# A change to a kernel

A Trainium2 kernel in raw Bass. Each change is traced through the code before it is run; then its result is given, and at the end why.

## The inputs

From the reference program:

~~~python
kernel_name = 'mk_flamingo_gated_d4_seqx_r8_20a6da'
~~~

The reference program's inputs, by name, type and shape:

~~~text
x: float32 [4, 256, 256]
ctx_1024: float32 [4, 256, 128]
fside_BxS2xS2_0: float32 [4, 256, 256]
g_xattn: float32 [4]
g_ffn: float32 [4]
L0_xattn_Wq: float32 [128, 128]
L0_xattn_bq: float32 [128]
L0_xattn_Wk: float32 [128, 128]
L0_xattn_bk: float32 [128]
L0_ffn_gate_W_packed: int32 [2048, 128]
L0_ffn_gate_scales: float32 [2048, 8]
L0_ffn_up_W_packed: int32 [2048, 128]
L0_ffn_up_scales: float32 [2048, 8]
L0_ffn_down_W_packed: int32 [256, 1024]
L0_ffn_down_scales: float32 [256, 64]
L1_ffn_Wr: float32 [16, 256]
L1_ffn_bias: float32 [16]
L1_ffn_Wg: float32 [16, 256, 128]
L1_ffn_Wu: float32 [16, 256, 128]
L1_ffn_Wd: float32 [16, 128, 256]
L1_ffn_sWg: float32 [256, 128]
L1_ffn_sWu: float32 [256, 128]
L1_ffn_sWd: float32 [128, 256]
L2_xattn_Wq: float32 [256, 256]
L2_xattn_bq: float32 [256]
L2_xattn_Wk: float32 [128, 256]
L2_xattn_bk: float32 [256]
L2_xattn_Wv: float32 [128, 256]
L2_xattn_bv: float32 [256]
L2_xattn_Wkv_dca: float32 [128, 512]
L2_xattn_bkv_dca: float32 [512]
L2_xattn_qn_w: float32 [16]
L2_xattn_qn_b: float32 [16]
L2_xattn_kn_w: float32 [16]
L2_xattn_kn_b: float32 [16]
L2_xattn_kn_dca_w: float32 [16]
L2_xattn_kn_dca_b: float32 [16]
L2_xattn_Wo: float32 [256, 256]
L2_xattn_bo: float32 [256]
L2_ffn_ln_w: float32 [256]
L2_ffn_ln_b: float32 [256]
L2_ffn_W1: float32 [1024, 256]
L2_ffn_b1: float32 [1024]
L2_ffn_W2: float32 [256, 1024]
L2_ffn_b2: float32 [256]
L3_xattn_in_proj_w: float32 [256, 128]
L3_xattn_conv_w: float32 [256, 1, 4]
L3_xattn_conv_b: float32 [256]
L3_xattn_x_proj_w: float32 [40, 256]
L3_xattn_dt_proj_w: float32 [256, 8]
L3_xattn_dt_proj_b: float32 [256]
L3_xattn_A_log: float32 [256, 16]
L3_xattn_D: float32 [256]
L3_ffn_gate_w: float32 [8, 256]
L3_ffn_gate_proj: float32 [8, 176, 256]
L3_ffn_up_proj: float32 [8, 176, 256]
L3_ffn_down_proj: float32 [8, 256, 176]
~~~

## The kernel

This version passes the check below. Parts that the changes do not touch are left out, as marked.

~~~python
from contextlib import ExitStack
import concourse.bass as bass
from concourse import mybir
P = 128
B, S, D, C = 4, 256, 256, 128
T = B * S
NT = T // P
KD = D // P
HALF = T // 2
TPH = HALF // P
LN_EPS = 1e-5
ROUND = 12582912.0
ALU = mybir.AluOpType
ACT = mybir.ActivationFunctionType
AX = mybir.AxisListType
# ... lines 16 to 25 left out
        self.eng, self.sem, self.n = eng, sem, 0
    def mark(self, ins):
        ins.then_inc(self.sem, 1)
        self.n += 1
    def settle(self):
        self.eng.wait_ge(self.sem, self.n)
    def link(self, ins):
        self.mark(ins)
        self.settle()
def build(nc, a, out):
    with ExitStack() as ctx:
        def sb(name, shape, dt=F32):
            return ctx.enter_context(nc.sbuf_tensor(name, shape, dt))
        s_out = ctx.enter_context(nc.semaphore("out_stored"))
        held = []
        def sem(name):
            held.append(nc.alloc_semaphore(name=name))
            return held[-1]
# ... lines 44 to 49 left out
        ps = ctx.enter_context(nc.psum_tensor("ps", [P, 8, 512], F32))
# ... lines 51 to 53 left out
        hT = sb("hT", [P, KD, T])
        ctxT = sb("ctxT", [P, T])
# ... lines 56 to 70 left out
        regA = sb("regA", [P, 12288])
        g8 = sb("g8", [P, 8])
        rt3, rt7 = sb("rt3", [P, KD, 16]), sb("rt7", [P, KD, 8])
# ... lines 74 to 79 stand in the diff
        high = ExitStack()
        regC = high.enter_context(nc.sbuf_tensor("regC", [P, WORDS_C], F32, side="right"))
        class Arena:
            def __init__(self, *regs):
                self.regs = [[r, 0, r.shape[1]] for r in regs]
            def take(self, shape, dt=F32):
                n = 1
                for s in shape:
                    n *= s
                words = n if dt in (F32, I32, U32) else (n + 1) // 2
                words = (words + 7) // 8 * 8
                for r in self.regs:
                    if r[1] + words <= r[2]:
                        v = r[0][:, r[1]:r[1] + (n if dt in (F32, I32, U32) else n // 2)]
                        r[1] += words
                        break
                else:
                    raise ValueError(f"arena full for {shape}: {[(q[1], q[2]) for q in self.regs]}")
                if dt != F32:
                    v = v.bitcast(dt)
                if len(shape) > 1:
                    names = "abcde"[:len(shape)]
                    v = v.rearrange(f"p ({' '.join(names)}) -> p {' '.join(names)}",
                                    **{k: s for k, s in zip(names[1:], shape[1:])})
                return v
# ... lines 105 to 109 left out
        def norm_on_vector(dve, v, s_var, s_sd, s_h, interleave=False, src=x, dst=h):
# ... lines 111 to 129 left out
        def turn_on_tensor(pe, src, bank0, s_src, src_at, s_turned, dst_psum=None, idn=None, after=None):
# ... lines 131 to 141 left out
        def turned(bank, pt=None):
# ... lines 143 to 273 left out
        NST, DTR, TAPS = 16, 8, 4
# ... lines 275 to 277 left out
        cw = arS.take([KD, TAPS + 3])
# ... lines 279 to 288 left out
        def stage1():
# ... lines 290 to 328 left out
            with nc.Block("stage1") as block:
# ... lines 330 to 392 left out
                    def row(g, j):
                        hf, n = divmod(g, NST)
                        if g == 0:
                            pe.wait_ge(s_max, KD)
                        else:
                            pe.wait_ge((s_bu, s_hc)[j], g)
                        r = j * NST + n
                        nc.tensor.matmul(ps[:, 6 + j, :], selb[0:3 * NBC, r:r + 1].broadcast_to([3 * NBC, P]),
                                         bcs[0:3 * NBC, hf * HALF:(hf + 1) * HALF],
                                         start=True, stop=True).then_inc((s_b, s_c)[j], 1)
# ... lines 403 to 472 left out
                def _(dve):
# ... lines 474 to 530 left out
                    def scan_group(g):
# ... lines 532 to 546 left out
                        for k in range(KD):
                            ins = nc.vector.tensor_tensor(hc[:, g % 2, k, :], hs[:, k, :], ps[:, 7, :], ALU.mult)
# ... lines 549 to 836 left out
        s_w3, s_w7 = (ctx.enter_context(nc.semaphore(n)) for n in ("w3_loaded", "w7_loaded"))
        NE3, NE7, F7 = 16, 8, 176
        KD_SLOTS = 2 * T
        NC3 = NE3 + 1
        UW3, NB3 = 4 * P + D, (KD_SLOTS + NE3 * (P - 1)) // P
        W3 = regB[:, 0:NC3 * UW3]
# ... lines 843 to 914 left out
        def turn_w5(pe, wq5, s_wq, s_wqT):
# ... lines 916 to 921 left out
            for k in range(FF // P):
                for o in range(KD):
                    c0 = (k % 4) * D + o * P
# ... lines 925 to 927 left out
        def keep_w5(act, s_wqT):
            act.wait_ge(s_wqT, 1)
# ... lines 930 to 935 stand in the diff
            fsize = [min(P, F - i * P) for i in range(FT)]
            GU = 2 * F
            DOWN = KD * GU
            NG, NY = 4, 4
            NR = 2 * NT
            lg, ex = ar.take([NT, E]), ar.take([NT, E])
            top, idx, idf, wk = ar.take([NT, 8]), ar.take([NT, 8], U32), ar.take([NT, 2]), ar.take([NT, 2])
            col = ar.take([3, NT])
            oh = ar.take([2, NT, E])
            both = ar.take([NT, E], BF16)
# ... lines 946 to 959 left out
            xg = ar.take([NG, D])
# ... lines 961 to 964 left out
            yk = ar.take([2, NT, D])
# ... lines 966 to 971 stand in the diff
                 "var sd h hTp hT v lg ein exp hrow unit both rank tokr ohr inv eb rid "
                 "xTp xT gu sil itm iTp iT y yo x").split())
            s_got = [sem(f"{tag}_got{i}") for i in range(NG)]
            s_st = [sem(f"{tag}_stored{i}") for i in range(NY)]
# ... lines 976 to 990 stand in the diff
                    if store:
# ... lines 992 to 994 left out
                                         x[:, hf * TPH:(hf + 1) * TPH, :]).then_inc(s_out, 16)
# ... lines 996 to 1001 stand in the diff
                        if b >= NG:
                            pool.wait_ge(s_xTp, b - NG + 1)
                        nc.gpsimd.indirect_dma_start(xg[:, b % NG, :], None, h_rows,
                                                     bass.IndirectOffsetOnAxis(rowid[:, b:b + 1], 0)).then_inc(s_got[b % NG], 16)
# ... lines 1006 to 1015 left out
                def _(act):
# ... lines 1017 to 1036 left out
                    for i in range(NB + 1):
                        if i < NB:
                            keep_x(i)
                        if i >= 1:
# ... lines 1041 to 1047 stand in the diff
                    turn_on_tensor(pe, h, 2, s_h, lambda t: t + 1, s_hTp)
                    pe.wait_ge(s_hT, NT // 2)
# ... lines 1050 to 1057 left out
                    flat = both.rearrange("p t e -> p (t e)")
# ... lines 1059 to 1111 left out
                    for i in range(NB + NS + 3):
# ... lines 1113 to 1118 left out
                            gate_up(i - 1, at[i - 1])
                        if 2 <= i <= NB + NS + 1:
# ... lines 1121 to 1126 stand in the diff
                def _(dve):
                    v = Steps(dve, s_v)
                    norm_on_vector(dve, v, s_var, s_sd, s_h)
# ... lines 1130 to 1135 stand in the diff
                        v.link(nc.vector.tensor_tensor(lg, psl, bias[:, :].unsqueeze(1).broadcast_to([P, NT, E]), ALU.add))
                        v.link(nc.vector.tensor_reduce(col[:, 0, :], lg, AX.X, ALU.max))
                        nc.vector.tensor_tensor(lg, lg, over(col[:, 0, :]), ALU.subtract).then_inc(s_ein, 1)
# ... lines 1139 to 1191 left out
                    for k in range(2):
                        o = slice(k * NT, (k + 1) * NT)
                        ins = nc.vector.tensor_tensor(tokr[:, o, 1, :], ohb[:, o, :],
# ... lines 1195 to 1230 left out
                    for i in range(1, NB + NS + 3):
# ... lines 1232 to 1235 left out
                        if i >= 3:
                            if i - 3 < NB:
                                keep_rows(i - 3)
                            else:
# ... lines 1240 to 1246 stand in the diff
                        v.link(nc.vector.scalar_tensor_tensor(x[:, t, :], yk[:, 0, t, :], wk[:, t, 0:1], x[:, t, :],
                                                              ALU.mult, ALU.add))
# ... lines 1249 to 1326 stand in the diff
                            sp.wait_ge(s_lhc, g - 1)
                        for j in range(2):
                            sp.dma_start(rows_l[:, g % 2, j, :], bc_rows[j * NST + n, HALF:T].partition_broadcast(P)
# ... lines 1330 to 1377 stand in the diff
                        pool.wait_ge(s_lhc, g + 1)
                        if g >= 1:
                            pool.wait_ge(s_ly, 16 * g)
                        nc.gpsimd.dma_start(yssm[:, :, HALF:T], hcl[:, g % 2], accum_op=ALU.add).then_inc(s_ly, 16)
                    pool.wait_ge(s_ly, 16 * NLATE)
# ... lines 1383 to 1416 stand in the diff
                            act.wait_ge(s_pv, NH // 2 * (b - 1))
                        dst = (k4T, q4T, q4T)[i]
                        blks = slice(hf * NBLK // 2, (hf + 1) * NBLK // 2)
                        nc.scalar.copy(flat(dst[:, b % 2, blks]), flat(ps[:, 2 * hf:2 * hf + 2, :])).then_inc(s_Te, 1)
# ... lines 1421 to 1425 left out
                    def evacuate_values(j):
                        act.wait_ge(s_pv, j + 1)
                        if j >= 2:
                            act.wait_ge(s_pt, j - 1)
                        nc.scalar.copy(pvT[0:VW, j % 2, :], ps[0:VW, 6 + j % 2, :]).then_inc(s_pe, 1)
                    def late_decays(g):
# ... lines 1432 to 1438 stand in the diff
                            src = dt_late[:, k, :].rearrange("p (b l) -> p b l", b=2)[:, :, 1:S]
                            nc.scalar.activation(dAl[:, g % 2, k, :, 1:S], src, ACT.Exp,
                                                 scale=alog_late[:, k, n:n + 1]).then_inc(s_ldA, 1)
# ... lines 1442 to 1459 left out
                    for i in range(4):
                        act.wait_ge(s_oP, i + 1)
# ... lines 1462 to 1493 stand in the diff
                            for t in range(2):
                                c0 = (blk % 2) * S + t * P
                                m = nc.tensor.transpose(ps[:, blk // 2, c0:c0 + P],
                                                        flat(src[:, b % 2, t])[:, blk * P:(blk + 1) * P], ident[:, :])
                        m.then_inc(s_T, 1)
                    def maximum_scores(b, g):
# ... lines 1500 to 1502 left out
                        for i in range(4):
                            hd = h0 + i
# ... lines 1505 to 1509 left out
                    def prepare(b, slot):
# ... lines 1511 to 1519 left out
                        elif MAX0 <= slot < MAX0 + 8:
                            if slot == MAX0:
                                pe.wait_ge(s_Te, 6 * b + 4)
                            maximum_scores(b, slot - MAX0)
                        elif slot == TM:
                            pe.wait_ge(s_qm, b + 1)
# ... lines 1526 to 1531 stand in the diff
                            pe.wait_ge(s_p, n - 1)
                        r = slice(HC * (hd % 2), HC * (hd % 2) + KA)
# ... lines 1534 to 1537 left out
                        m.then_inc(s_s2, 1)
                    def values(n):
# ... lines 1540 to 1547 stand in the diff
                            m = nc.tensor.matmul(ps[0:VW, 6 + j % 2, (n % 2) * S:(n % 2 + 1) * S], vaug[:, 2 * b + kt, hd, :],
                                                 prob[:, n % 4, kt * S:(kt + 1) * S], start=kt == 0, stop=kt == 1)
                        if n % 2:
                            m.then_inc(s_pv, 1)
                    def turn_values(j):
                        pe.wait_ge(s_pe, j + 1)
                        for i in range(4):
# ... lines 1555 to 1562 stand in the diff
                            if b >= 0:
                                if n + 1 < NHB and slot + 1 < NH:
                                    scores(n + 1)
                                values(n)
                                if n >= 2 and n % 2 == 0:
# ... lines 1568 to 1577 stand in the diff
                        for k in range(KD):
                            m = nc.tensor.matmul(ps[:, 4 + t // 2, (t % 2) * D:(t % 2 + 1) * D], hT[:, k, t * P:(t + 1) * P],
                                                 wo[:, k, :], start=k == 0, stop=k == KD - 1)
                        if t % 2:
                            m.then_inc(s_fin, 1)
                @block.vector
# ... lines 1584 to 1624 stand in the diff
                        for src, pad, lo, his, s_done in (
                                (kview, kpad, HD, (0, 2 * HD), s_kp), (groups(q), qpad, 2 * HD, (0, HD), s_qp))[which:which + 1]:
                            dst = pad[:, b % 2].rearrange("p t g d -> p (t g) d").bitcast(F32R)
                            sv = src[:, 2 * b * NH:2 * (b + 1) * NH, :]
                            for c0 in his:
                                v.mark(nc.vector.tensor_copy(dst[:, :, c0:c0 + HD], sv))
                            v.settle()
                            nc.vector.tensor_tensor(dst[:, :, lo:lo + HD], sv, dst[:, :, 0:HD].bitcast(F32),
                                                    ALU.subtract).then_inc(s_done, 1)
                    def maxima(b, g):
# ... lines 1635 to 1637 left out
                        dst = nm[:, b % 2, t, h0:h0 + 4, :].rearrange("p (c j) d -> p j c d", j=2)
# ... lines 1639 to 1658 left out
                    def late_step(g, step):
                        wide = lambda j: rows_l[:, g % 2, j, :].unsqueeze(1).broadcast_to([P, KD, HALF])
# ... lines 1661 to 1675 left out
                        else:
# ... lines 1677 to 1687 stand in the diff
                            n = b * NH + slot
# ... lines 1689 to 1694 left out
                            if n in late_at:
# ... lines 1696 to 1702 stand in the diff
                            if b + 2 < B and step == 1:
                                affine_heads(b + 2)
                            if b + 2 < B and step == 2 and b >= 0:
                                dve.wait_ge(s_T, 3 * (b + 1))
                            if b + 2 < B and step in ((2, 3) if b >= 0 else (1,)):
# ... lines 1708 to 1713 stand in the diff
                        v.link(nc.vector.tensor_tensor(q[:, 2 * i:2 * i + 2, :], ps[:, 4 + i, :].rearrange("p (t n) -> p t n", t=2),
                                                       bo.unsqueeze(1).broadcast_to([P, 2, D]), ALU.add))
# ... lines 1716 to 1863 left out
        with (nc.sbuf_tensor("k4T", [P, 2, NBLK, S], F32R) as k4T,
              nc.sbuf_tensor("q4T", [P, 2, NBLK, S], F32R) as q4T,
              nc.sbuf_tensor("regD", [P, WORDS_B - 4 * NBLK * S], F32) as regD):
            stage4(k4T, q4T, regD)
        regB = low.enter_context(nc.sbuf_tensor("regB2", [P, WORDS_B], F32))
# ... lines 1869 to 1943 left out
~~~

## The check

Each version is built for the chip and then run in the instruction-level simulator with its race detector on. The run must end, and the outputs must be finite and agree with the reference within bounds. A version can fail by a data race, a semaphore race, a deadlock, NaN or inf, wrong values, a read of memory that it has not written, or a refusal by the build. The simulator fills memory that was never written with NaN and refuses most reads of bytes that still belong to an earlier tile.

## Change 1, to the kernel above

~~~diff
--- before.py
+++ after.py
@@ -74,6 +74,8 @@
         h_rows = nc.dram_tensor("h_rows", (T, D), F32).ap()
         y_rows = nc.dram_tensor("y_rows", (31 * P, D), F32).ap()
         bias3 = sb("bias3", [P, 16])
+        qn, kn, mask = sb("qn", [P, 2, 16]), sb("kn", [P, 2, 2, 16]), sb("mask4", [P, 2, 2])
+        bvc = sb("bvc", [P, 2, KD])
         WORDS_B = WORDS_C = 13056
         low = ExitStack()
         regB = low.enter_context(nc.sbuf_tensor("regB", [P, WORDS_B], F32))
@@ -930,6 +932,67 @@
             nc.scalar.copy(W1q[:, :, :], psb[:, 2:4, 0:FF])
             act.wait_ge(s_wqT, 2)
             nc.scalar.copy(W2q[:, :, :].rearrange("p (b k) n -> p b (k n)", b=2), psb[:, 4:6, 0:FF])
+        s_w4 = ctx.enter_context(nc.semaphore("w4_loaded"))
+        NH, HD, NDCA = 16, 16, 16
+        HPAD, EPS4 = 2 * HD, 1e-6
+        NMAIN = S - NDCA
+        NG4 = 2 * NH
+        kv = regC[:, 0:NT * D].rearrange("p (t n) -> p t n", t=NT)
+        HELD4 = 4688
+        REST_C = slice(NT * D, WORDS_C - HELD4)
+        held4 = Arena(regC[:, WORDS_C - HELD4:])
+        wkv4, bkv4 = held4.take([2, 2 * D]), held4.take([2, 2 * D])
+        wq4 = held4.take([3, D])
+        bq4 = wq4[:, 2, :]
+        wk4 = held4.take([2, D])
+        ctxm, ctxd = held4.take([B, P]), held4.take([B, P])
+        mean4 = held4.take([3, 3 * NH])
+        st4, dev4 = held4.take([2, NG4]), held4.take([B, NG4])
+        LOADS4 = 12 + 16
+        heads = lambda w: w.rearrange("p t (g d) -> p (t g) d", d=HD)
+        keys_of = lambda w: w.rearrange("p t (g d) -> p (t g) d", d=HPAD)[:, :, 0:HD]
+        def load_w4(sp):
+            row = lambda nm, n: a[nm].partition_broadcast(n)
+            for dst, src in ((wkv4[:, 0, :], a["q4_wkv"]), (wkv4[:, 1, :], a["q4_wdca"]), (wq4[:, 0:2, :], a["q4_wq"]),
+                             (bkv4[:, 0, :], row("q4_bkv", P)), (bkv4[0:NMAIN - P, 1, :], row("q4_bkv", NMAIN - P)),
+                             (bkv4[NMAIN - P:P, 1, :], row("q4_bdca", NDCA)), (bq4, row("q4_bq", P)),
+                             (mask[:, :, :], a["q4_mask"]), (qn[:, :, :], row("q4_qn", P)), (kn[:, 0], row("q4_kn", P)),
+                             (kn[0:NMAIN - P, 1], row("q4_kn", NMAIN - P)), (kn[NMAIN - P:P, 1], row("q4_kd", NDCA))):
+                sp.dma_start(dst, src).then_inc(s_w4, 16)
+        def load_bv4(sp):
+            for j, nm in enumerate(("q4_bkv", "q4_bdca")):
+                cols = a[nm].rearrange("(k g two d) -> two g d k", k=KD, two=2, d=HD)[1]
+                for g in range(P // HD):
+                    sp.dma_start(bvc[g * HD:(g + 1) * HD, j, :], cols[g]).then_inc(s_w4, 16)
+        def split_context(pool, s_ctx):
+            c = ctxT[:, :].rearrange("p (b two n) -> p b two n", two=2, n=P)[:, :, 1, :]
+            nc.gpsimd.tensor_copy(ctxm[:, :, 0:NMAIN - P], c[:, :, 0:NMAIN - P]).then_inc(s_ctx, 1)
+            nc.gpsimd.memset(ctxm[:, :, NMAIN - P:P], 0.0).then_inc(s_ctx, 1)
+            nc.gpsimd.memset(ctxd[:, :, 0:NMAIN - P], 0.0).then_inc(s_ctx, 1)
+            nc.gpsimd.tensor_copy(ctxd[:, :, NMAIN - P:P], c[:, :, NMAIN - P:P]).then_inc(s_ctx, 1)
+        def center_weights(dve, v, s_cw):
+            dve.wait_ge(s_w4, 16 * LOADS4)
+            parts = ((keys_of(wkv4), heads(wk4)), (keys_of(bkv4), keys_of(bkv4)), (heads(wq4), heads(wq4)))
+            for i, (w, _) in enumerate(parts):
+                v.mark(nc.vector.tensor_reduce(mean4[:, i, 0:w.shape[1]], w, AX.X, ALU.add))
+            v.settle()
+            for i, (w, _) in enumerate(parts):
+                m = mean4[:, i, 0:w.shape[1]]
+                v.mark(nc.vector.tensor_scalar(m, m, 1.0 / HD, None, ALU.mult))
+            v.settle()
+            for i, (w, dst) in enumerate(parts):
+                n = w.shape[1]
+                nc.vector.tensor_tensor(dst, w, mean4[:, i, 0:n].unsqueeze(2).broadcast_to([P, n, HD]),
+                                        ALU.subtract).then_inc(s_cw, 1)
+        def project_keys(pe, b, s_k4):
+            for j in range(2):
+                o = ps[:, 6 + b % 2, j * D:(j + 1) * D]
+                if j == 0:
+                    m = nc.tensor.matmul(o, ctxT[:, 2 * b * P:(2 * b + 1) * P], wk4[:, 0, :], start=True, stop=True)
+                else:
+                    nc.tensor.matmul(o, ctxm[:, b, :], wk4[:, 0, :], start=True, stop=False)
+                    m = nc.tensor.matmul(o, ctxd[:, b, :], wk4[:, 1, :], start=False, stop=True)
+            m.then_inc(s_k4, 1)
         def sparse_moe(tag, E, F, NB, W, WE, router, gate_col, s_weights, loads, ar, shared=False, bias=None,
                        with_w5=False, store=False):
             FT = -(-F // P)
@@ -966,6 +1029,9 @@
             if with_w5:
                 raw5, wq5, tmp5, am5 = ar.take([2, KD * FF]), ar.take([2, KD * FF], BF16), ar.take([QW]), ar.take([3, QW // BLK])
                 s_wq, s_wqT = sem(f"{tag}_wq"), sem(f"{tag}_wqT")
+                s_ctx, s_cw, s_k4, s_k4e, s_k4b, s_k4q, s_k4v, s_k4s = (
+                    sem(f"{tag}_keys_" + n) for n in "ctx cw mm kept bias sq var root".split())
+                sq4 = xg.rearrange("p n d -> p (n d)").rearrange("p (n d) -> p n d", n=2)
             NS = NT if shared else 0
             (s_var, s_sd, s_h, s_hTp, s_hT, s_v, s_lg, s_ein, s_exp, s_hrow, s_unit, s_both, s_rank, s_tokr, s_ohr, s_inv, s_eb, s_rid,
              s_xTp, s_xT, s_gu, s_sil, s_itm, s_iTp, s_iT, s_y, s_yo, s_x) = (sem(f"{tag}_" + n) for n in (
@@ -976,15 +1042,19 @@
             s_yk = [sem(f"{tag}_yk{i}") for i in range(NT)]
             over = lambda v: v.unsqueeze(2).broadcast_to([P, NT, E])
             xrows = out.rearrange("b (h p) d -> p (b h) d", p=P)
+            KEYS_AT = [NB + 1 + 2 * b for b in range(B)]
             with nc.Block(tag) as block:
                 @block.sync
                 def _(sp):
                     if with_w5:
+                        load_w4(sp)
                         load_w5(sp, raw5)
                     for i in range(2):
                         sp.wait_ge(s_h, NT // 2 * (i + 1))
                         sp.dma_start(h_rows.rearrange("(t p) d -> p t d", p=P)[:, i * NT // 2:(i + 1) * NT // 2, :],
                                      h[:, i * NT // 2:(i + 1) * NT // 2, :]).then_inc(s_hrow, 16)
+                    if with_w5:
+                        load_bv4(sp)
                     for b in range(NB):
                         sp.wait_ge(s_yo, b + 1)
                         sp.dma_start(y_rows[b * P:(b + 1) * P, :], yo[:, b % NY, :]).then_inc(s_st[b % NY], 16)
@@ -996,6 +1066,8 @@
                         sp.wait_ge(s_out, 32)
                 @block.gpsimd
                 def _(pool):
+                    if with_w5:
+                        split_context(pool, s_ctx)
                     pool.wait_ge(s_hrow, 32)
                     pool.wait_ge(s_rid, 1)
                     for b in range(NB):
@@ -1041,7 +1113,21 @@
                             silu(i - 1)
                     for u in range(NB, NB + NS):
                         silu(u)
+                        if with_w5 and u in KEYS_AT:
+                            b = KEYS_AT.index(u)
+                            act.wait_ge(s_k4, b + 1)
+                            nc.scalar.copy(kv[:, 2 * b:2 * b + 2, :].rearrange("p t n -> p (t n)"),
+                                           ps[:, 6 + b % 2, :]).then_inc(s_k4e, 1)
                     if with_w5:
+                        for b in range(B):
+                            act.wait_ge(s_k4b, b + 1)
+                            if b >= 2:
+                                act.wait_ge(s_k4v, b - 1)
+                            nc.scalar.activation(sq4[:, b % 2, :], kv[:, 2 * b:2 * b + 2, :].rearrange("p t n -> p (t n)"),
+                                                 ACT.Square).then_inc(s_k4q, 1)
+                        for b in range(B):
+                            act.wait_ge(s_k4v, b + 1)
+                            nc.scalar.activation(dev4[:, b, :], dev4[:, b, :], ACT.Sqrt).then_inc(s_k4s, 1)
                         keep_w5(act, s_wqT)
                 @block.tensor
                 def _(pe):
@@ -1121,6 +1207,15 @@
                             turn_hidden(i - 2)
                         if i >= 3:
                             down(i - 3, at[i - 3])
+                        if with_w5 and i - 3 in KEYS_AT:
+                            b = KEYS_AT.index(i - 3)
+                            if b == 0:
+                                pe.wait_ge(s_ctx, 4)
+                                pe.wait_ge(s_cw, 3)
+                                pe.wait_ge(s_yo, NB)
+                            elif b >= 2:
+                                pe.wait_ge(s_k4e, b - 1)
+                            project_keys(pe, b, s_k4)
                     if with_w5:
                         turn_w5(pe, wq5, s_wq, s_wqT)
                 @block.vector
@@ -1130,6 +1225,8 @@
                     nc.vector.tensor_scalar(tri[:, :], iota[:, :], pcol[:, 0:1], None, ALU.is_gt).then_inc(s_unit, 1)
                     nc.vector.memset(ones[:, :], 1.0).then_inc(s_unit, 1)
                     nc.vector.memset(unit, 1.0).then_inc(s_unit, 1)
+                    if with_w5:
+                        center_weights(dve, v, s_cw)
                     dve.wait_ge(s_lg, 1)
                     psl = ps[:, 6, 0:NT * E].rearrange("p (t e) -> p t e", e=E)
                     if shared:
@@ -1240,7 +1337,33 @@
                                 add_shared(i - 3)
                         if with_w5:
                             quantize_w5(dve, v, i, raw5, wq5, tmp5, am5, s_wq)
+                    def key_biases(b):
+                        dve.wait_ge(s_k4e, b + 1)
+                        k_ = heads(kv[:, 2 * b:2 * b + 2, :])
+                        nc.vector.tensor_tensor(k_, k_, keys_of(bkv4), ALU.add).then_inc(s_k4b, 1)
+                    def key_variances(b):
+                        dve.wait_ge(s_k4q, b + 1)
+                        v.link(nc.vector.tensor_reduce(st4[:, b % 2, :], sq4[:, b % 2, :].rearrange("p (g d) -> p g d", d=HD),
+                                                       AX.X, ALU.add))
+                        nc.vector.tensor_scalar(dev4[:, b, :], st4[:, b % 2, :], 1.0 / HD, EPS4, ALU.mult,
+                                                ALU.add).then_inc(s_k4v, 1)
+                    def scale_keys(b):
+                        dve.wait_ge(s_k4s, b + 1)
+                        dve.wait_ge(s_k4q, b + 1)
+                        v.link(nc.vector.reciprocal(dev4[:, b, :], dev4[:, b, :]))
+                        k_ = heads(kv[:, 2 * b:2 * b + 2, :])
+                        v.link(nc.vector.tensor_tensor(k_, k_, dev4[:, b, :].unsqueeze(2).broadcast_to([P, NG4, HD]), ALU.mult))
+                    def affine_keys(b):
+                        k_ = kv[:, 2 * b:2 * b + 2, :].rearrange("p t (g d) -> p t g d", d=HD)
+                        for row, op in ((0, ALU.mult), (1, ALU.add)):
+                            v.link(nc.vector.tensor_tensor(k_, k_, kn[:, :, row, :].unsqueeze(2).broadcast_to([P, 2, NH, HD]), op))
                     for t in range(NT):
+                        if with_w5:
+                            for step in (key_biases, key_variances, scale_keys)[t // 2:t // 2 + 1]:
+                                step(2 * (t % 2))
+                                step(2 * (t % 2) + 1)
+                            if t == NT - 2:
+                                affine_keys(0)
                         dve.wait_ge(s_yk[t], 32)
                         if shared:
                             dve.wait_ge(s_x, t + 1)
@@ -1249,78 +1372,56 @@
                         nc.vector.scalar_tensor_tensor(x[:, t, :], yk[:, 1, t, :], wk[:, t, 1:2], x[:, t, :],
                                                        ALU.mult, ALU.add).then_inc(s_x, 1)
         def stage3():
-            sparse_moe("stage3", NE3, P, NB3, W3, UW3, rt3, 5, s_w3, 7, Arena(regA, regC), shared=True, bias=bias3,
+            sparse_moe("stage3", NE3, P, NB3, W3, UW3, rt3, 5, s_w3, 7, Arena(regA, regC[:, REST_C]), shared=True, bias=bias3,
                        with_w5=True)
-        NH, HD, NDCA = 16, 16, 16
-        HPAD = 2 * HD
-        SCALE4, EPS4 = HD ** -0.5, 1e-6
-        NMAIN = S - NDCA
+        SCALE4 = HD ** -0.5
         VW = 2 * (HD + 1)
         HC, KS, KA = 64, 3 * HD, 3 * HD + 4
         HPB = P // HC
         NBLK = NH // HPB
         def stage4(k4T, q4T, regD):
-            ar = Arena(regA, regD, regC)
+            ar = Arena(regA, regD, regC[:, NT * D:WORDS_C - 7 * T])
             qpad, kpad = ar.take([2, 2, NH, HC]), ar.take([2, 2, NH, HC])
-            kv = ar.take([NT, 2 * D])
             q = ar.take([NT, D])
             NG = 2 * NH
-            late = ar.take([7 * T])
+            late = regC[:, WORDS_C - 7 * T:]
             dAl = late[:, 0:2 * T].rearrange("p (r k b l) -> p r k b l", r=2, k=KD, b=2)
             rows_l = late[:, 2 * T:4 * T].rearrange("p (r j n) -> p r j n", r=2, j=2)
             dBl = late[:, 4 * T:5 * T].rearrange("p (k n) -> p k n", k=KD)
             hcl = late[:, 5 * T:7 * T].rearrange("p (r k n) -> p r k n", r=2, k=KD)
-            early = Arena(late)
+            early = Arena(late[:, 0:7 * T - HELD4])
             sq = early.take([2, NG * HD])
             vaug = ar.take([NT, NH, VW])
             prob = ar.take([4, 2 * S])
-            wq, wkv, wdca, wo = early.take([KD, D]), early.take([2 * D]), early.take([2 * D]), ar.take([KD, D])
-            ctxm, ctxd = early.take([B, P]), early.take([B, P])
-            bkv = early.take([2, 2 * D])
-            bq, bo = early.take([D]), ar.take([D])
-            qn, kn = ar.take([2, HD]), ar.take([2, 2, HD])
-            mask = ar.take([2, 2])
-            st = early.take([3, 2, NG])
-            dev = ar.take([B, 2, NG])
+            wo, bo = ar.take([KD, D]), ar.take([D])
+            st = early.take([2, NG])
+            dev = ar.take([B, NG])
             rz = ar.take([8])
             pvT = ar.take([2, 2 * S])
             nm = ar.take([2, 2, NH, 2])
             o = h
             part = cnt1[:, :].rearrange("p (c d) -> p c d", d=HD)
-            (s_var, s_sd, s_h, s_hTp, s_hT, s_wk, s_w, s_v, s_q, s_qe, s_kv, s_kve, s_kb, s_qv, s_qs, s_sqi, s_sq, s_kp, s_qp, s_T, s_Te,
-             s_s1, s_mx, s_qm, s_s2, s_p, s_pv, s_pe, s_pt, s_o, s_oP, s_oT, s_fin, s_ctx, s_va) = (
-                sem("s4_" + n) for n in ("var sd h hTp hT wk w v q qe kv kve kb qv qs sqi sq kp qp T Te s1 mx qm s2 p pv pe pt o oP oT "
-                                         "fin ctx va").split())
+            (s_var, s_sd, s_h, s_hTp, s_hT, s_bo, s_w, s_v, s_q, s_qe, s_vmm, s_vp, s_qv, s_qs, s_sq, s_kp, s_qp, s_T, s_Te,
+             s_s1, s_mx, s_qm, s_s2, s_p, s_pv, s_pe, s_pt, s_o, s_oP, s_oT, s_fin, s_va) = (
+                sem("s4_" + n) for n in ("var sd h hTp hT bo w v q qe vmm vp qv qs sq kp qp T Te s1 mx qm s2 p pv pe pt o oP oT "
+                                         "fin va").split())
             s_lrow = [sem(f"s4_late_rows{i}") for i in range(2)]
             s_ldA, s_lbu, s_lscan, s_lhc, s_ly, s_lzero = (sem("s4_late_" + n) for n in "dA bu scan hc y zero".split())
             groups = lambda w: w.rearrange("p t (g d) -> p (t g) d", d=HD)
-            kview = kv.rearrange("p t (g d) -> p (t g) d", d=HPAD)[:, :, 0:HD]
+            kview = groups(kv)
             wide = lambda c: c.unsqueeze(2).broadcast_to([P, NG, HD])
             NHB = B * NH
-            NSET, NVB = 2 + 8 + 4, 4
+            NSET, NVB = 1 + 2 + 8 + 4, 3
             TK, TQ, MAX0, TM = 0, 2, 4, 13
             def flat(v):
                 return v.rearrange("p a b -> p (a b)")
             with nc.Block("stage4") as block:
                 @block.sync
                 def _(sp):
-                    sp.dma_start(wkv, a["q4_wkv"]).then_inc(s_wk, 16)
-                    sp.dma_start(wdca, a["q4_wdca"]).then_inc(s_wk, 16)
-                    sp.dma_start(mask, a["q4_mask"]).then_inc(s_w, 16)
-                    sp.dma_start(wq, a["q4_wq"]).then_inc(s_w, 16)
-                    row = lambda nm: a[nm].partition_broadcast(P)
-                    sp.dma_start(bkv[:, 0, :], row("q4_bkv")).then_inc(s_w, 16)
-                    sp.dma_start(bkv[0:NMAIN - P, 1, :], a["q4_bkv"].partition_broadcast(NMAIN - P)).then_inc(s_w, 16)
-                    sp.dma_start(bkv[NMAIN - P:P, 1, :], a["q4_bdca"].partition_broadcast(NDCA)).then_inc(s_w, 16)
-                    sp.dma_start(bq, row("q4_bq")).then_inc(s_w, 16)
-                    sp.dma_start(bo, row("q4_bo")).then_inc(s_w, 16)
-                    sp.dma_start(qn, row("q4_qn")).then_inc(s_w, 16)
-                    sp.dma_start(kn[:, 0], row("q4_kn")).then_inc(s_w, 16)
-                    sp.dma_start(kn[0:NMAIN - P, 1], a["q4_kn"].partition_broadcast(NMAIN - P)).then_inc(s_w, 16)
-                    sp.dma_start(kn[NMAIN - P:P, 1], a["q4_kd"].partition_broadcast(NDCA)).then_inc(s_w, 16)
+                    sp.dma_start(bo, a["q4_bo"].partition_broadcast(P)).then_inc(s_w, 16)
                     sp.dma_start(wo, a["q4_wo"]).then_inc(s_w, 16)
                     sp.wait_ge(s_qs, B)
-                    sp.wait_ge(s_kb, 3 * B)
+                    sp.wait_ge(s_vp, NVB * B)
                     for g in range(NLATE):
                         n = NST - NLATE + g
                         if g >= 2:
@@ -1330,48 +1431,20 @@
                                          ).then_inc(s_lrow[g % 2], 16)
                 @block.gpsimd
                 def _(pool):
-                    c = ctxT[:, :].rearrange("p (b two n) -> p b two n", two=2, n=P)[:, :, 1, :]
-                    nc.gpsimd.tensor_copy(ctxm[:, :, 0:NMAIN - P], c[:, :, 0:NMAIN - P]).then_inc(s_ctx, 1)
-                    nc.gpsimd.memset(ctxm[:, :, NMAIN - P:P], 0.0).then_inc(s_ctx, 1)
-                    nc.gpsimd.memset(ctxd[:, :, 0:NMAIN - P], 0.0).then_inc(s_ctx, 1)
-                    nc.gpsimd.tensor_copy(ctxd[:, :, NMAIN - P:P], c[:, :, NMAIN - P:P]).then_inc(s_ctx, 1)
+                    nc.gpsimd.memset(vaug[:, 0::2, :, HD + 1:2 * HD + 1], 0.0).then_inc(s_va, 1)
                     for v_ in (qpad, kpad):
                         nc.gpsimd.memset(v_.rearrange("p a t g d -> p (a t g) d")[:, :, KS:HC], 0.0).then_inc(s_va, 1)
-                    pool.wait_ge(s_va, 2)
-                    pool.wait_ge(s_w, 16 * 12)
+                    pool.wait_ge(s_va, 3)
                     for t in range(2):
                         for j in range(4):
                             ones = kpad[:, :, t, :, KS + j]
                             nc.gpsimd.tensor_scalar(ones, ones, mask[:, t, j % 2:j % 2 + 1], None, ALU.add).then_inc(s_va, 1)
-                    pool.wait_ge(s_va, 10)
+                    pool.wait_ge(s_va, 11)
                     for par in range(2):
                         for j in range(2):
                             c0 = j * (HD + 1) + HD
                             ones = kpad[:, 0, par, :, KS + j].unsqueeze(1).broadcast_to([P, NT // 2, NH])
                             nc.gpsimd.tensor_copy(vaug[:, par::2, :, c0], ones).then_inc(s_va, 1)
-                    def add_biases(b):
-                        for t in (2 * b, 2 * b + 1):
-                            pool.wait_ge(s_kve, t + 1)
-                            nc.gpsimd.tensor_tensor(kv[:, t, :], kv[:, t, :], bkv[:, t % 2, :], ALU.add).then_inc(s_kb, 1)
-                        pool.wait_ge(s_qe, b + 1)
-                        nc.gpsimd.tensor_tensor(q[:, 2 * b:2 * b + 2, :], q[:, 2 * b:2 * b + 2, :],
-                                                bq.unsqueeze(1).broadcast_to([P, 2, D]), ALU.add).then_inc(s_kb, 1)
-                    def place_values(b):
-                        pool.wait_ge(s_kb, 3 * (b + 1))
-                        for t in (2 * b, 2 * b + 1):
-                            for j in range(2):
-                                mk = mask[:, t % 2, j:j + 1]
-                                src = kv[:, t, :].rearrange("p (g d) -> p g d", d=HPAD)[:, :, HD:HPAD]
-                                c0 = j * (HD + 1)
-                                nc.gpsimd.tensor_scalar(vaug[:, t, :, c0:c0 + HD], src, mk, None,
-                                                        ALU.mult).then_inc(s_va, 1)
-                    add_biases(0)
-                    add_biases(1)
-                    place_values(0)
-                    add_biases(2)
-                    add_biases(3)
-                    for b in range(1, B):
-                        place_values(b)
                     pool.wait_ge(s_qs, B)
                     nc.gpsimd.memset(dAl[:, :, :, :, 0:1].rearrange("p r k b l -> p (r k b) l"), 0.0).then_inc(s_lzero, 1)
                     for g in range(NLATE):
@@ -1383,34 +1456,31 @@
                 @block.scalar
                 def _(act):
                     norm_on_scalar(act, s_var, s_sd)
-                    def keep_kv(t):
-                        act.wait_ge(s_kv, t + 1)
-                        nc.scalar.copy(kv[:, t, :], ps[:, t % 4, :]).then_inc(s_kve, 1)
-                    def keep_q(b):
-                        act.wait_ge(s_q, b + 1)
-                        nc.scalar.copy(flat(q[:, 2 * b:2 * b + 2, :]), ps[:, 4 + b, :]).then_inc(s_qe, 1)
+                    def keep_values(b):
+                        act.wait_ge(s_vmm, b + 1)
+                        for t in (2 * b, 2 * b + 1):
+                            src = ps[:, b, (t % 2) * D:(t % 2 + 1) * D].rearrange("p (g d) -> p g d", d=HD)
+                            for j in range(1 + t % 2):
+                                c0 = j * (HD + 1)
+                                nc.scalar.activation(vaug[:, t, :, c0:c0 + HD], src, ACT.Copy,
+                                                     scale=mask[:, t % 2, j:j + 1]).then_inc(s_vp, 1)
                     def squares(b):
-                        act.wait_ge(s_sqi, 2 * b + 2)
-                        for i, src in enumerate((kview, groups(q))):
-                            nc.scalar.activation(sq[:, i, :].rearrange("p (g d) -> p g d", d=HD),
-                                                 src[:, NG * b:NG * (b + 1), :], ACT.Square).then_inc(s_sq, 1)
+                        act.wait_ge(s_qe, b + 1)
+                        if b >= 2:
+                            act.wait_ge(s_qv, b - 1)
+                        nc.scalar.activation(sq[:, b % 2, :], flat(q[:, 2 * b:2 * b + 2, :]), ACT.Square).then_inc(s_sq, 1)
                     def roots(b):
                         act.wait_ge(s_qv, b + 1)
-                        nc.scalar.activation(dev[:, b], st[:, 0], ACT.Sqrt).then_inc(s_qs, 1)
-                    keep_kv(0)
-                    keep_kv(1)
+                        nc.scalar.activation(dev[:, b], st[:, b % 2], ACT.Sqrt).then_inc(s_qs, 1)
+                    keep_values(0)
+                    keep_values(1)
                     for i in range(NT // 2):
                         act.wait_ge(s_hTp, i + 1)
                         nc.scalar.copy(hT[:, :, i * 2 * P:(i + 1) * 2 * P], turned(4 + i)).then_inc(s_hT, 1)
-                        if i == 0:
-                            keep_q(0)
-                    for b in range(1, B):
-                        keep_kv(2 * b)
-                        keep_kv(2 * b + 1)
-                        keep_q(b)
-                        if b == 1:
-                            squares(0)
-                            roots(0)
+                    squares(0)
+                    keep_values(2)
+                    keep_values(3)
+                    roots(0)
                     def evacuate(b, i, hf):
                         act.wait_ge(s_T, 3 * b + i + 1)
                         if i == 0 and b >= 2:
@@ -1432,7 +1502,6 @@
                         n = NST - NLATE + g
                         if g == 0:
                             act.wait_ge(s_qs, B)
-                            act.wait_ge(s_kb, 3 * B)
                         if g >= 2:
                             act.wait_ge(s_lscan, g - 1)
                         for k in range(KD):
@@ -1462,32 +1531,38 @@
                         nc.scalar.copy(hT[:, :, i * 2 * P:(i + 1) * 2 * P], turned(i)).then_inc(s_oT, 1)
                 @block.tensor
                 def _(pe):
-                    def project_kv(t):
-                        if t >= 4:
-                            pe.wait_ge(s_kve, t - 3)
-                        if t % 2 == 0:
-                            m = nc.tensor.matmul(ps[:, t % 4, :], ctxT[:, t * P:(t + 1) * P], wkv, start=True, stop=True)
-                        else:
-                            nc.tensor.matmul(ps[:, t % 4, :], ctxm[:, t // 2, :], wkv, start=True, stop=False)
-                            m = nc.tensor.matmul(ps[:, t % 4, :], ctxd[:, t // 2, :], wdca, start=False, stop=True)
-                        m.then_inc(s_kv, 1)
+                    def project_v(b):
+                        vcols = lambda i: wkv4[:, i, :].rearrange("p (g d) -> p g d", d=HPAD)[:, :, HD:HPAD]
+                        for t in (2 * b, 2 * b + 1):
+                            o_ = ps[:, b, (t % 2) * D:(t % 2 + 1) * D]
+                            if t % 2 == 0:
+                                m = nc.tensor.matmul(o_, ctxT[:, t * P:(t + 1) * P], vcols(0), start=True, stop=True)
+                            else:
+                                nc.tensor.matmul(o_, ctxm[:, b, :], vcols(0), start=True, stop=False)
+                                m = nc.tensor.matmul(o_, ctxd[:, b, :], vcols(1), start=False, stop=True)
+                        m.then_inc(s_vmm, 1)
                     def project_q(b):
                         pe.wait_ge(s_hT, b + 1)
                         for t in (2 * b, 2 * b + 1):
                             for k in range(KD):
                                 m = nc.tensor.matmul(ps[:, 4 + b, (t % 2) * D:(t % 2 + 1) * D],
-                                                     hT[:, k, t * P:(t + 1) * P], wq[:, k, :], start=k == 0, stop=k == KD - 1)
+                                                     hT[:, k, t * P:(t + 1) * P], wq4[:, k, :], start=k == 0, stop=k == KD - 1)
                         m.then_inc(s_q, 1)
-                    pe.wait_ge(s_wk, 32)
-                    project_kv(0)
-                    pe.wait_ge(s_ctx, 4)
-                    project_kv(1)
+                    def project_value_bias():
+                        pe.wait_ge(s_w, 32)
+                        pe.wait_ge(s_Te, 6 * B)
+                        for j in range(2):
+                            for k in range(KD):
+                                m = nc.tensor.matmul(ps[:, 0, 0:D], bvc[:, j, k:k + 1].broadcast_to([P, P]), wo[:, k, :],
+                                                     start=j == 0 and k == 0, stop=j == 1 and k == KD - 1)
+                        m.then_inc(s_bo, 1)
+                    project_v(0)
+                    project_v(1)
                     turn_on_tensor(pe, h, 4, s_h, lambda t: t + 1, s_hTp)
-                    pe.wait_ge(s_w, 16 * 12)
                     project_q(0)
+                    project_v(2)
+                    project_v(3)
                     for b in range(1, B):
-                        project_kv(2 * b)
-                        project_kv(2 * b + 1)
                         project_q(b)
                     def turn_heads(src, b):
                         for blk in range(NBLK):
@@ -1526,6 +1601,8 @@
                             turn_heads(qpad, b)
                     def scores(n):
                         b, hd = divmod(n, NH)
+                        if n == 0:
+                            pe.wait_ge(s_qe, B)
                         if hd == 0:
                             pe.wait_ge(s_Te, 6 * b + 6)
                         if n >= 2:
@@ -1540,8 +1617,8 @@
                         b, hd = divmod(n, NH)
                         j = n // 2
                         pe.wait_ge(s_p, n + 1)
-                        if hd == 0:
-                            pe.wait_ge(s_va, NSET + NVB * (b + 1))
+                        if n == 0:
+                            pe.wait_ge(s_va, NSET)
                         if n % 2 == 0 and j >= 2:
                             pe.wait_ge(s_o, j - 1)
                         for kt in range(2):
@@ -1555,8 +1632,7 @@
                             m = nc.tensor.transpose(ps[:, 6 + j % 2, i * VW:(i + 1) * VW],
                                                     pvT[0:VW, j % 2, i * P:(i + 1) * P], ident[0:VW, 0:VW])
                         m.then_inc(s_pt, 1)
-                    pe.wait_ge(s_kve, NT)
-                    pe.wait_ge(s_qe, 4)
+                    pe.wait_ge(s_vp, NVB * B)
                     for b in range(-1, B):
                         for slot in range(NH):
                             n = b * NH + slot
@@ -1568,10 +1644,13 @@
                                     turn_values(n // 2 - 1)
                             if b + 1 < B:
                                 prepare(b + 1, slot)
+                            elif slot == 2:
+                                project_value_bias()
                         if b + 1 < B:
                             scores((b + 1) * NH)
                     turn_values(NHB // 2 - 1)
                     pe.wait_ge(s_o, NHB // 2)
+                    pe.wait_ge(s_bo, 2)
                     turn_on_tensor(pe, o, 0, None, None, s_oP)
                     pe.wait_ge(s_oT, 4)
                     for t in range(NT):
@@ -1584,41 +1663,32 @@
                 def _(dve):
                     v = Steps(dve, s_v)
                     norm_on_vector(dve, v, s_var, s_sd, s_h)
-                    dve.wait_ge(s_w, 16 * 12)
                     dve.wait_ge(s_va, NSET)
-                    def both(b):
-                        return [(i, src[:, NG * b:NG * (b + 1), :]) for i, src in enumerate((kview, groups(q)))]
-                    def center_heads(b):
-                        dve.wait_ge(s_kb, 3 * (b + 1))
-                        if b >= 1:
-                            dve.wait_ge(s_qv, b)
-                        for i, src in both(b):
-                            v.mark(nc.vector.tensor_reduce(st[:, 1, i, :], src, AX.X, ALU.add))
-                        v.settle()
-                        v.link(nc.vector.tensor_scalar(st[:, 2], st[:, 1], 1.0 / HD, None, ALU.mult))
-                        for i, src in both(b):
-                            nc.vector.tensor_tensor(src, src, wide(st[:, 2, i, :]), ALU.subtract).then_inc(s_sqi, 1)
+                    def queries(b):
+                        return groups(q)[:, NG * b:NG * (b + 1), :]
+                    def keep_queries(b):
+                        dve.wait_ge(s_q, b + 1)
+                        nc.vector.tensor_tensor(q[:, 2 * b:2 * b + 2, :], ps[:, 4 + b, :].rearrange("p (t n) -> p t n", t=2),
+                                                bq4.unsqueeze(1).broadcast_to([P, 2, D]), ALU.add).then_inc(s_qe, 1)
                     def variances(b):
-                        dve.wait_ge(s_sq, 2 * b + 2)
-                        v.link(nc.vector.tensor_reduce(st[:, 1].rearrange("p a g -> p (a g)"),
-                                                       sq.rearrange("p a (g d) -> p (a g) d", d=HD), AX.X, ALU.add))
-                        if b >= 1:
-                            dve.wait_ge(s_qs, b)
-                        nc.vector.tensor_scalar(st[:, 0], st[:, 1], 1.0 / HD, EPS4, ALU.mult, ALU.add).then_inc(s_qv, 1)
+                        dve.wait_ge(s_sq, b + 1)
+                        if b >= 2:
+                            dve.wait_ge(s_qs, b - 1)
+                        v.link(nc.vector.tensor_reduce(st[:, b % 2], sq[:, b % 2].rearrange("p (g d) -> p g d", d=HD),
+                                                       AX.X, ALU.add))
+                        nc.vector.tensor_scalar(st[:, b % 2], st[:, b % 2], 1.0 / HD, EPS4, ALU.mult, ALU.add).then_inc(s_qv, 1)
                     def scale_heads(b):
                         dve.wait_ge(s_qs, b + 1)
-                        dve.wait_ge(s_sqi, 2 * b + 2)
+                        dve.wait_ge(s_qe, b + 1)
                         v.link(nc.vector.reciprocal(dev[:, b], dev[:, b]))
-                        for i, src in both(b):
-                            v.mark(nc.vector.tensor_tensor(src, src, wide(dev[:, b, i, :]), ALU.mult))
-                        v.settle()
+                        v.link(nc.vector.tensor_tensor(queries(b), queries(b), wide(dev[:, b]), ALU.mult))
                     def affine_heads(b):
-                        keys = kv[:, 2 * b:2 * b + 2, :].rearrange("p t (g d) -> p t g d", d=HPAD)[:, :, :, 0:HD]
-                        queries = both(b)[1][1]
+                        keys = kv[:, 2 * b:2 * b + 2, :].rearrange("p t (g d) -> p t g d", d=HD)
                         for row, op in ((0, ALU.mult), (1, ALU.add)):
-                            v.mark(nc.vector.tensor_tensor(keys, keys, kn[:, :, row, :].unsqueeze(2)
-                                                           .broadcast_to([P, 2, NH, HD]), op))
-                            v.mark(nc.vector.tensor_tensor(queries, queries, qn[:, row, :].unsqueeze(1)
+                            if b >= 1:
+                                v.mark(nc.vector.tensor_tensor(keys, keys, kn[:, :, row, :].unsqueeze(2)
+                                                               .broadcast_to([P, 2, NH, HD]), op))
+                            v.mark(nc.vector.tensor_tensor(queries(b), queries(b), qn[:, row, :].unsqueeze(1)
                                                            .broadcast_to([P, NG, HD]), op))
                             v.settle()
                     def pads(b, which):
@@ -1677,11 +1747,11 @@
                             dve.wait_ge(s_lscan, g + 1)
                             nc.vector.tensor_tensor(hcl[:, g % 2], hcl[:, g % 2], wide(1), ALU.mult).then_inc(s_lhc, 1)
                     late_at = {head: (g, step) for g, at in enumerate(LATE) for step, head in enumerate(at)}
-                    center_heads(0)
+                    pads(0, 0)
+                    keep_queries(0)
                     variances(0)
                     scale_heads(0)
                     affine_heads(0)
-                    pads(0, 0)
                     pads(0, 1)
                     for b in range(-1, B):
                         for slot in range(NH):
@@ -1696,7 +1766,7 @@
                                 late_step(*late_at[n])
                             if b == -1 and slot in (0, 1, 12, 13, 14, 15):
                                 c = 1 + max(0, slot - 10) // 2
-                                (center_heads, variances)[slot % 2](c)
+                                (keep_queries, variances)[slot % 2](c)
                             step = slot - (12 if b >= 0 else 2)
                             if b + 2 < B and step == 0:
                                 scale_heads(b + 2)
@@ -1708,6 +1778,9 @@
                                 for which in ((step - 2,) if b >= 0 else (0, 1)):
                                     pads(b + 2, which)
                     normalize(NHB // 2 - 1)
+                    dve.wait_ge(s_bo, 1)
+                    v.link(nc.vector.tensor_tensor(bo, ps[:, 0, 0:D], bo, ALU.add))
+                    dve.sem_inc(s_bo, 1)
                     for i in range(4):
                         dve.wait_ge(s_fin, i + 1)
                         xb = x[:, 2 * i:2 * i + 2, :]
~~~

### Trace

1. Hunks in order.
 - Adds SBUF tensors `qn`, `kn`, `mask4`, `bvc`.
 - Adds `kv` = regC words 0:2048, `held4` = the last 4688 words, and helpers `load_w4`, `load_bv4`, `split_context`, `center_weights`, `project_keys` (banks 6 and 7).
 - Adds semaphores `s_ctx` to `s_k4s`; `sq4` is a view of `xg`; `KEYS_AT` is new.
 - Stage 3 queues: sync loads, pool splits the context, ACT copies keys after `silu(u)` and then squares and takes roots, PE projects keys after `down`, DVE centers weights and later normalizes keys.
 - Stage 3's arena shrinks to regA plus `REST_C`.
 - Stage 4: values are projected into banks 0 to 3, ACT writes `vaug`, the value bias passes through `wo` into bank 0, `s_bo` is new, and `s_qe` moves to `scores(0)`.

2. Space in `held4`: 1024 + 1024 + 768 + 512 + 512 + 512 + 144 + 64 + 128 = 4688 words, exactly HELD4. `REST_C` is 2048:8368. Stage 3 has 12288 + 6320 = 18608 words; several takes are left out, so its total cannot be formed. In stage 4, `early` has 7168 - 4688 = 2480 words and needs 1024 + 64. These fit.

3. Does `center_weights` wait for loads that sync cannot issue? It waits for 16 * 28. The 12 loads are first on sync, and the 16 loads of `load_bv4` follow `wait_ge(s_h, NT)`. DVE runs `norm_on_vector` before `center_weights`, so `s_h` can reach 8. The internals of `load_w5` are left out; the printed order has no cycle here.

4. Values of the centering. `keys_of(wkv4)` gives 32 groups of 16, `heads(wq4)` gives 48, and `mean4` has 48 per row. The mean over a head of a linear projection equals the projection by mean weights plus the mean bias, so subtracting from weights and biases is equivalent. `v.settle()` separates sum, scale and subtraction. PE waits `s_cw` 3. Closed.

5. Value bias. `bvc` partition g*16+d, column k, holds feature k*128+g*16+d, which matches `wo[:, k, :]`. Each of the two softmaxes sums to one, so the biases can be added after normalization through `wo`. Bank 0 is written only after `s_Te` reaches 24. DVE waits `s_bo` 1, adds, settles, and raises it to 2; PE waits 2 before reusing bank 0. The two increments are ordered by the wait for 1, so no semaphore race appears.

6. Does the moved `s_qe` wait expose banks 4 to 7? Queries for b = 2 and 3 stay in banks 6 and 7 until DVE slots 12 and 14 of the first round. `turn_heads` uses `blk // 2`, banks 0 to 3, guarded by `s_vp` 12. The bank of `maximum_scores` is left out. In later rounds it runs beside scores and values, the latter in banks 6 and 7. `scores(0)` waits for `s_qe` 4. No printed line shows a collision.

7. Late buffers. `rows_l` (7936:9984) overlaps `wkv4` and part of `bkv4`; sync waits `s_qs` 4 and `s_vp` 12, so the value matmuls have finished. `dAl` (5888:7936) overlaps `sq` and `st`; `s_qs` 4 follows the last root. `wq4` is read before `s_q` 4, which precedes `s_qs` 4. Closed.

8. Key normalization slots on DVE. t = 0, 1 runs biases, 2, 3 variances, 4, 5 scaling, 6 the affine for b = 0. `sq4` slot reuse waits `s_k4v` b-1, which also orders the reuse of `st4`. `dev4` passes through `s_k4v` and `s_k4s`. Closed, provided the queues reach this point.

9. Placement of the key projections during the shared units. `KEYS_AT = [NB + 1 + 2 * b ...]` is NB+1, NB+3, NB+5, NB+7, with NS = 8. ACT runs `silu(u)` and, for u in `KEYS_AT`, `act.wait_ge(s_k4, b + 1)` before the next unit. Traced from u = NB: `silu(NB)` with no wait, `silu(NB+1)`, then a wait for `s_k4` 1. `silu(NB+2)` stands behind that wait on the same queue. The Trainium skill's PSUM page states that the ScalarE queue is strict FIFO, so it cannot overtake.

10. Where does PE raise `s_k4` to 1? The test is `i - 3 in KEYS_AT`, so the first trip is i = NB+4. The order in that trip is `gate_up(NB+3)`, `turn_hidden(i - 2)` = `turn_hidden(NB+2)`, `down(NB+1)`, then `project_keys(pe, 0, s_k4)`. The question is whether `turn_hidden(NB+2)` can finish without `silu(NB+2)`.

11. Indices checked one to one. ACT calls `silu(i - 1)` for i = 1..NB, then u = NB..NB+NS-1, which is units 0..NB+NS-1. PE calls `turn_hidden(i - 2)` for i = 2..NB+NS+1, the same units. The hidden tile of unit u is the product of its silu and its up half, signalled along `s_sil`, `s_itm`, `s_iTp`. The wait lines inside `turn_hidden` are left out, but the transpose consumes a value that `silu(u)` makes, and the passing version must order them.

12. The cycle: ACT, after `silu(NB+1)`, waits for `project_keys(0)`; PE reaches `project_keys(0)` only behind `turn_hidden(NB+2)`; that needs DVE's product for NB+2; that needs `silu(NB+2)`, behind ACT's wait. Matmuls keep program order by the Trainium skill's tensor engine page, and a blocked PE wait holds what follows. No other increment of `s_k4` exists: `m.then_inc(s_k4, 1)` occurs only in `project_keys`. The last trip has no such problem, since at i = NB+10 `turn_hidden` is past its range, but the first is never passed.

13. The additional PE waits are separate: `s_ctx` 4 and `s_cw` 3 are met early, and `s_yo` NB comes from routed rows already finished. They neither break nor cause the cycle.

14. Weighing: the space sum for stage 3 stays open through unseen takes, and the layout and late-buffer hazards close. The cycle among ACT, PE and DVE is independent of timing and lies in stage 3, before any stage 4 access. The forecast is a deadlock, with `act.wait_ge(s_k4, 1)` after unit NB+1 as the stuck wait.

Verdict before the run: it deadlocks (chance of passing: 12 in 100).

### Result

The version was refused by the build.

~~~text
ValueError: Your last dimension for in_q4_bkv ap.ap=[[1, 16], [256, 2]] isn't contiguous! This results in O(n) DMAs for 1 element each. Fix or silence with `dma_start(..., allow_slow_non_contiguous=True)` or `with nc.allow_non_contiguous_dma(reason=...)`, which add [1, 1] padding
  line 1375, in stage3: sparse_moe("stage3", NE3, P, NB3, W3, UW3, rt3, 5, s_w3, 7, Arena(regA, regC[:, REST_C]), shared=True, bias=bias3,
  line 1047, in sparse_moe: @block.sync
  line 1057, in _: load_bv4(sp)
  line 966, in load_bv4: sp.dma_start(bvc[g * HD:(g + 1) * HD, j, :], cols[g]).then_inc(s_w4, 16)
~~~

## Trying a fix

The message rejects the source of the DMA in `load_bv4`. `cols[g]` has the pattern [[1, 16], [256, 2]]: 16 adjacent floats of one head, then KD = 2 steps of 256. The rearrange to `two g d k` puts `k` last, so the last step is 256. The change introduced it with `bvc`. The `q4_bdca` pass has the same form and is mended by the same lines. A repair needs sources whose last step is 1: one DMA per `k`, each a run of 16 floats with a last dimension of size one, hence 2 * 8 * 2 = 32 loads in `LOADS4`. Steps 9 to 12 of the trace also give a separate deadlock that this refusal hides: ACT waits for `s_k4` before `silu(u + 1)`, which `turn_hidden(u + 1)` needs ahead of `project_keys`. The copy must follow `silu(u + 1)`, and the last one needs an extra trip.

~~~diff
--- before.py
+++ after.py
@@ -949,5 +949,5 @@
         mean4 = held4.take([3, 3 * NH])
         st4, dev4 = held4.take([2, NG4]), held4.take([B, NG4])
-        LOADS4 = 12 + 16
+        LOADS4 = 12 + 32
         heads = lambda w: w.rearrange("p t (g d) -> p (t g) d", d=HD)
         keys_of = lambda w: w.rearrange("p t (g d) -> p (t g) d", d=HPAD)[:, :, 0:HD]
@@ -962,7 +962,8 @@
         def load_bv4(sp):
             for j, nm in enumerate(("q4_bkv", "q4_bdca")):
-                cols = a[nm].rearrange("(k g two d) -> two g d k", k=KD, two=2, d=HD)[1]
+                cols = a[nm].rearrange("(k g two d o) -> two k g d o", k=KD, two=2, d=HD, o=1)[1]
                 for g in range(P // HD):
-                    sp.dma_start(bvc[g * HD:(g + 1) * HD, j, :], cols[g]).then_inc(s_w4, 16)
+                    for k in range(KD):
+                        sp.dma_start(bvc[g * HD:(g + 1) * HD, j, k:k + 1], cols[k, g]).then_inc(s_w4, 16)
         def split_context(pool, s_ctx):
             c = ctxT[:, :].rearrange("p (b two n) -> p b two n", two=2, n=P)[:, :, 1, :]
@@ -1112,8 +1113,9 @@
                         if i >= 1:
                             silu(i - 1)
-                    for u in range(NB, NB + NS):
-                        silu(u)
-                        if with_w5 and u in KEYS_AT:
-                            b = KEYS_AT.index(u)
+                    for u in range(NB, NB + NS + 1):
+                        if u < NB + NS:
+                            silu(u)
+                        if with_w5 and u - 1 in KEYS_AT:
+                            b = KEYS_AT.index(u - 1)
                             act.wait_ge(s_k4, b + 1)
                             nc.scalar.copy(kv[:, 2 * b:2 * b + 2, :].rearrange("p t n -> p (t n)"),
~~~

Each source becomes [[1, 16], [1, 1]] and each destination one word on 16 partitions, so the last step is 1. The wait becomes 16 * 44 = 704, matched by 12 + 32 loads. ACT now waits only after the unit that `turn_hidden` needs, and the copy for unit NB + 7 falls in the extra trip. Open risks are the stage 3 arena total, the use of banks 6 and 7 by left-out lines, and `maximum_scores` in stage 4. These keep the chance moderate. Chance of passing: 62 in 100.

The patched version passed the check.

The run confirms that the build accepts the patched version and that it ends with right values; it was not run on a chip. For the refusal the patch only quiets the check: 512 elements still move singly, now in 32 DMAs. The try says that a repair "needs sources whose last step is 1"; that is too strict, since the message also names a flag and a context manager that let the strided source through. The try also states the deadlock as given, but it is only likely. The moved key copy has no run of its own, and the cycle it removes rests on left-out waits in `turn_hidden`.

## Why change 1 failed

The rule that decides is the builder's: in raw Bass, as here, a DMA source whose last dimension is strided is refused unless the caller allows it. The Trainium skill's DMA page agrees that such a dimension lowers to one descriptor per element. Before the change no load filled `bvc`. The value biases came in whole rows, by `partition_broadcast`, with a last step of 1.

The destination asks for one word per partition and column, so a source with one `k` per DMA passes the rule without making longer runs. The values were addressed correctly from the start.

The second rule concerns queue order: a wait may not stand ahead of an instruction, on its own in-order queue, that the awaited increment needs. No run showed this fault by itself.

On a chip. The build refuses this version, so no program exists and nothing reaches a chip.

The trace in hindsight. Steps 3 and 5 touched the loads but did not form their access pattern. Step 3 counted "the 16 loads of `load_bv4`", and step 5 matched `bvc` to `wo`; both assumed that `dma_start` takes `cols[g]` as it stands.

Steps 9 to 12 found a second fault, a cycle. Step 14 made it the forecast, which the result did not bear out: the build refused the DMA before any wait could be reached. The cycle was not run, and it remains likely, since the waits inside `turn_hidden` are left out. The patched version does not have it: `u - 1 in KEYS_AT` puts the first key copy after `silu(NB+2)`, and the loop's added trip takes the last copy.

Step 7 is incomplete: `bq4` is the third row of `wq4`, read by DVE in `keep_queries`. That read raises `s_qe`, which the squares and roots follow, so `s_qs` 4 covers it.

To carry over. For each new `dma_start` on a rearranged DRAM view, write out its [step, count] pairs and check that the last dimension is not strided, before tracing waits, because this builder refuses a strided last dimension unless a flag or a context manager allows it.
